# A change to a kernel

A Trainium2 kernel in raw Bass. Each change is traced through the code before it is run; then its result is given, and at the end why.

## The inputs

From the reference program:

~~~python
kernel_name = 'mk_decoder_preln_d2_seqx_r4_6cd10b'
~~~

The reference program's inputs, by name, type and shape:

~~~text
x: float32 [32, 112, 256]
ctx_1024: float32 [32, 375, 256]
mask_1x1xSxS2_if1: int32 [1, 1, 112, 375]
mask_BxS2_bf1: bool [32, 375]
L0_attn_W_in: float32 [256, 1024]
L0_attn_dw_kernel: float32 [4, 512]
L0_attn_pw_kernel: float32 [512, 512]
L0_attn_conv_bias: float32 [512]
L0_attn_W_x: float32 [512, 32]
L0_attn_W_dt: float32 [16, 512]
L0_attn_b_dt: float32 [512]
L0_attn_A_log: float32 [512, 8]
L0_attn_D: float32 [512]
L0_attn_W_out: float32 [512, 256]
L0_xattn_wq: float32 [256, 256]
L0_xattn_bq: float32 [256]
L0_xattn_wk: float32 [256, 256]
L0_xattn_bk: float32 [256]
L0_xattn_wv: float32 [256, 256]
L0_xattn_bv: float32 [256]
L0_xattn_wo: float32 [256, 256]
L0_xattn_bo: float32 [256]
L0_ffn_Wg: float32 [256, 8]
L0_ffn_We: float32 [256, 256]
L0_ffn_be: float32 [256]
L1_attn_w_qkv: float32 [768, 256]
L1_attn_w_conv1: float32 [256]
L1_xattn_Wq: float32 [256, 256]
L1_xattn_Wk: float32 [256, 256]
L1_xattn_Wv: float32 [256, 256]
L1_xattn_Wo: float32 [256, 256]
L1_xattn_bo: float32 [256]
L1_ffn_q_w: float32 [256, 256]
L1_ffn_q_b: float32 [256]
L1_ffn_k_w: float32 [256, 128]
L1_ffn_k_b: float32 [128]
L1_ffn_v_w: float32 [256, 128]
L1_ffn_v_b: float32 [128]
L1_ffn_o_w: float32 [256, 256]
L1_ffn_o_b: float32 [256]
L1_ffn_router_w: float32 [256, 8]
L1_ffn_router_b: float32 [8]
L1_ffn_w1: float32 [8, 256, 512]
L1_ffn_b1: float32 [8, 512]
L1_ffn_w2: float32 [8, 512, 256]
L1_ffn_b2: float32 [8, 256]
~~~

## The kernel

This version passes the check below. Parts that the changes do not touch are left out, as marked.

~~~python
from contextlib import ExitStack
import numpy as np
import concourse.bass as bass
from concourse import mybir
F32 = mybir.dt.float32
BF16 = mybir.dt.bfloat16
ALU = mybir.AluOpType
ACT = mybir.ActivationFunctionType
AX_X = mybir.AxisListType.X
B, S, D = 32, 112, 256
SK = 375
KC, KP = 3, 125
# ... lines 13 to 32 left out
def reuse(eng, sem, count):
    if not (isinstance(count, int) and count <= 0):
        eng.wait_ge(sem, count)
# ... lines 36 to 79 left out
def mamba(nc, keep, name, w):
    G = 4
    GROUPS = B // G
    T = G * S
# ... lines 84 to 88 left out
    with ExitStack() as stack:
# ... lines 90 to 274 left out
        def _(act):
# ... lines 276 to 278 left out
            def read_rows(g):
# ... lines 280 to 282 left out
                for c in range(DC):
                    act.activation(normed_t[:, c, :], front(g, c)[:, 0:T], ACT.Copy).then_inc(front_read[c % 2], 1)
            def read_inner_half(g):
                reuse(act, mixed_ready, STEPS * g)
                for m in range(IC):
                    act.activation(padded[:, m, :, TAPS - 1:], front(g, 2 + m)[:, 0:T].rearrange("p (b s) -> p b s", b=G),
                                   ACT.Copy).then_inc(front_read[m % 2], 1)
# ... lines 290 to 299 left out
            def skip(g):
                reuse(act, gated, g)
                for c in range(IC):
                    last = act.activation(skip_term[:, c, :], inner[:, c, :], ACT.Copy, scale=skip_w[:, c:c + 1])
                last.then_inc(skip_ready, 1)
            def read_low(g):
                act.wait_ge(row_done[0], use_of_low(g) + 1)
                reuse(act, split, 5 * g)
                act.activation(low[:, :], row_bank[0][0:LOW, 0:T], ACT.Copy).then_inc(row_read[0], 1)
            def stack_parts(g):
                for k in range(2):
                    reuse(act, row_done[k], use_of_row(g - 1, k, N))
                for k, (part, made) in enumerate(((part1, 1), (part2, 3), (rest2, 4))):
                    act.wait_ge(split, 5 * g + made)
                    act.activation(low_parts[k * LOW:(k + 1) * LOW, :], part[:, :], ACT.Copy).then_inc(stacked, 1)
# ... lines 315 to 352 left out
            act.activation(own_row[:, :, :], own_row_f32[:, :, :], ACT.Copy).then_inc(setup, 1)
# ... lines 354 to 453 left out
def attention_queries(nc, keep, name, queries_t, wo, out_bias, w_q, w_o, b_q, b_v, b_o):
    G = 4
    GROUPS = B // G
    T = G * S
    with ExitStack() as stack:
# ... lines 459 to 465 left out
        turn_bank = [[psum(f"turn_bank{n}{c}", [128, 512]) for c in range(DC)] for n in range(2)]
# ... lines 467 to 470 left out
        normed_ready, turned, turned_read = sem("normed_ready"), sem("turned"), sem("turned_read")
# ... lines 472 to 492 left out
        def _(pe):
            def turn(i):
                n = i % 2
                reuse(pe, turned_read, DC * (i - 1))
                for c in range(DC):
                    for b in range(G):
                        pe.wait_ge(normed_ready, G * i + b + 1)
                        last = pe.transpose(turn_bank[n][c][:, b * S:(b + 1) * S], normed[n][:, b, c * 128:(c + 1) * 128],
                                            keep.ident[0:S, 0:S])
                    last.then_inc(turned, 1)
# ... lines 503 to 525 left out
        def _(act):
            def read_rows(i):
                n = i % 2
                reuse(act, queries_done[DC - 1], i - 1)
                for c in range(DC):
                    act.wait_ge(turned, DC * i + c + 1)
                    act.activation(normed_t[n][:, c, :], turn_bank[n][c][:, 0:T], ACT.Copy).then_inc(turned_read, 1)
            act.wait_ge(loaded, LOADED)
            act.wait_ge(bias_done, 1)
            act.activation(out_bias[:, :], bias_bank[0:S, 0:D], ACT.Copy).then_inc(bias_ready, 1)
            read_rows(0)
            for i in range(GROUPS):
# ... lines 538 to 543 left out
                else:
                    act.activation(out, query_bank[0][:, 0:T], ACT.Copy).then_inc(queries_read[0], 1)
        @block.vector
        def _(dve):
            def rows(i):
                n = i % 2
                reuse(dve, turned, DC * (i - 1))
# ... lines 551 to 564 left out
def attention_heads(nc, keep, name, queries_t, heads_out, ctx_t, w_k, w_v, b_k, head_rows, mask, masked_t, key_mask):
# ... lines 566 to 569 left out
    T = G * S
    LAST = NQ * B
    with ExitStack() as stack:
# ... lines 573 to 579 left out
        values = [sb(f"values{n}", [KP, KC, H, VP]) for n in range(2)]
# ... lines 581 to 585 left out
        probs_t = [sb(f"probs_t{n}", [KP, KC, T]) for n in range(2)]
        sums_t = sb("sums_t", [128, NQ * S])
        inverse = sb("inverse", [S, H])
        if replaced:
            mask_raw = sb("mask_raw", [S, SK], mybir.dt.int32)
            masked_raw = sb("masked_raw", [KP, KC, S], mybir.dt.int32)
            masked = sb("masked", [S, SK])
            masked_on_keys = sb("masked_on_keys", [KP, KC, S])
# ... lines 594 to 604 left out
        turn_bank = [psum(f"turn_bank{n}", [128, 512]) for n in range(2)]
# ... lines 606 to 614 left out
        turned, turned_by_dve, turned_by_act, weighed = (
            sem(n) for n in ("turned", "turned_by_dve", "turned_by_act", "weighed"))
# ... lines 617 to 631 left out
        def live(t, c, lag):
            return not isinstance(t, int) or 0 <= NQ * t + c - lag < LAST
# ... lines 634 to 645 left out
        def _(sp):
# ... lines 647 to 651 left out
            if replaced:
                sp.dma_start(mask_raw[:, :], mask).then_inc(weights_in, 16)
                sp.dma_start(masked_raw[:, :, :], masked_t.rearrange("(c p) s -> p c s", c=KC)).then_inc(weights_in, 16)
# ... lines 655 to 659 left out
            for t in (2, 3):
                sp.wait_ge(proj_done, place(t - 3, "values2") + 1)
                sp.dma_start(context[t % 2][:, :, :], ctx_t[t].rearrange("(c p) k -> p c k", p=128)).then_inc(context_in[t % 2], 16)
            with sp.Fori(2, B // 2) as i:
                for s in range(2):
                    sp.wait_ge(proj_done, place(2 * i + s - 3, "values2") + 1)
                    sp.dma_start(context[s][:, :, :],
                                 ctx_t[bass.ds(2 * i + s, 1)].rearrange("o (c p) k -> p (o c) k", p=128)
                                 ).then_inc(context_in[s], 16)
        @block.gpsimd
        def _(pool):
            def add_key_mask(t, s):
                reuse(pool, key_mask_added, t - 1)
                reuse(pool, max_ready, H * (t - 1))
                pool.tensor_copy(key_row[:, s, :], mask_raw[:, bass.ds(t, 1), :].rearrange("p o k -> p (o k)")
                                 ).then_inc(key_row_ready, 1)
                pool.wait_ge(key_row_ready, t + 1)
                pool.sem_inc(key_mask_started, 1)
                pool.tensor_scalar(added[s][:, :], key_row[:, s, :], -1.0, 1e10, ALU.add, ALU.mult).then_inc(key_mask_added, 1)
            def spread_queries(t, s):
                reuse(pool, scores_done, NQ * (t - 1))
                pool.tensor_tensor(queries[s][:, :, :, :],
                                   queries_t[:, :, bass.ds(t, 1), :].rearrange("p m o q -> p m (o q)").unsqueeze(2).broadcast_to([128, DC, 2, S]),
                                   own_head[:, :].unsqueeze(1).unsqueeze(3).broadcast_to([128, DC, 2, S]), ALU.mult).then_inc(queries_ready, 1)
            def weigh_masked(t, s):
                pool.wait_ge(masked_exp_ready, t + 1)
                first = isinstance(t, int) and t == 0
                pool.wait_ge(proj_read, place(t, "masked_values" if first else "sums") + 1)
                pool.tensor_tensor(masked_part[:, :, :], masked_values[s][:, :, :],
                                   masked_exp[:, :].unsqueeze(2).broadcast_to([S, H, VW]), ALU.mult).then_inc(masked_part_ready, 1)
            def row_of(t, s):
                if has(t + 1):
                    if not replaced:
                        add_key_mask(t + 1, 1 - s)
                    spread_queries(t + 1, 1 - s)
                if replaced and has(t - 1):
                    weigh_masked(t - 1, 1 - s)
            pool.wait_ge(weights_in, N_WEIGHTS)
            if replaced:
                pool.tensor_scalar(masked[:, :], mask_raw[:, :], 0.0, None, ALU.is_equal).then_inc(masks, 1)
                pool.tensor_scalar(masked_on_keys[:, :, :], masked_raw[:, :, :], 0.0, None, ALU.is_equal).then_inc(masks, 1)
                pool.wait_ge(masks, 1)
                pool.tensor_scalar(added[0][:, :], masked[:, :], -BIG, None, ALU.mult).then_inc(masks, 1)
            all_rows(pool, row_of)
        @block.tensor
        def _(pe):
            def project(t, s, what):
                pe.wait_ge(proj_read, place(t, what)) if not (isinstance(t, int) and t < 0 and what == "keys0") else None
                if what == "masked_values":
                    for kc in range(KC):
                        last = pe.matmul(proj_bank[0:S, 0:H * VW], masked_on_keys[:, kc, :], values[s][:, kc, :, 0:VW],
                                         start=kc == 0, stop=kc == KC - 1)
                elif what in ("keys0", "keys1"):
                    m = int(what == "keys1")
                    if m == 0:
                        pe.wait_ge(context_in[1 - s], 8 * (t + 1 - (1 - s)) + 16)
                    for c in range(DC):
                        last = pe.matmul(proj_bank[:, 0:SK], wk[:, c, m * 128:(m + 1) * 128], context[1 - s][:, c, :],
                                         start=c == 0, stop=c == DC - 1)
                elif what in ("values01", "values2"):
                    for j, kc in enumerate((0, 1) if what == "values01" else (2,)):
                        for c in range(DC):
                            last = pe.matmul(proj_bank[0:KP, j * D:(j + 1) * D], context[1 - s][:, c, kc * KP:(kc + 1) * KP],
                                             wv[:, c, :], start=c == 0, stop=c == DC - 1)
                else:
                    pe.wait_ge(sums_ready, t)
                    for c in range(NQ):
                        last = pe.transpose(proj_bank[0:S, c * 128:(c + 1) * 128], sums_t[:, c * S:(c + 1) * S], keep.ident[:, :])
                last.then_inc(proj_done, 1)
            def score(t, s, c):
                q = NQ * t + c
                if c == 0:
                    pe.wait_ge(queries_ready, t + 1)
                    pe.wait_ge(proj_read, place(t - 1, "keys1") + 1)
                reuse(pe, max_ready, G * q)
                m, j = c // 2, c % 2
                for g in range(G):
                    band = slice(32 * g, 32 * (g + 1))
                    last = pe.matmul(score_bank[g][0:S, 0:SK], queries[s][band, m, j, :], keys[s][band, m, :], start=True, stop=True)
                last.then_inc(scores_done, 1)
# ... lines 740 to 750 stand in the diff
                last.then_inc(turned, 1)
            def weigh(q, t, s, c):
                par = c % 2
# ... lines 754 to 761 stand in the diff
                                         probs_t[par][:, kc, g * S:(g + 1) * S], start=kc == 0, stop=kc == KC - 1)
                last.then_inc(weighed, 1)
            def row_of(t, s):
                for c in range(NQ):
                    q = NQ * t + c
                    if live(t, c, 3):
                        back = t - 1 if c < 3 else t
                        weigh(q - 3, back, (1 - s) if c < 3 else s, (c + 1) % NQ)
                    if c == 0 and replaced and has(t):
                        project(t, s, "masked_values")
                    if c == 3 and has(t - 1):
                        project(t, s, "values2") if has(t + 1) else None
                    if live(t, c, 2):
                        turn(q - 2, c % 2, 0)
                        turn(q - 2, c % 2, 1)
                    if has(t + 1):
                        if c == 3 and not has(t - 1):
                            project(t, s, "values2")
                        if c < 3:
                            project(t, s, ("keys0", "keys1", "values01")[c])
                    if c == 3 and has(t - 1):
                        project(t, s, "sums")
                    if live(t, c, 2):
                        turn(q - 2, c % 2, 2)
                    if live(t, c, -1):
                        forward = t if c < 3 else t + 1
                        score(forward, s if c < 3 else 1 - s, (c + 1) % NQ)
            pe.wait_ge(weights_in, N_WEIGHTS)
            pe.wait_ge(constants, 2)
            if replaced:
                pe.wait_ge(masks, 3)
            all_rows(pe, row_of)
        @block.vector
        def _(dve):
            def add_mask_and_max(q, t, s, par, g):
                if g == 0:
                    if not replaced:
                        dve.wait_ge(key_mask_added, t + 1)
                    dve.wait_ge(scores_done, q + 1)
                    reuse(dve, probs_ready, G * (q - 1))
                    dve.sem_inc(max_started, 1)
                dve.tensor_tensor_reduce(scores[par][:, g, :], score_bank[g][0:S, 0:SK], added[s][:, :], 1.0, -BIG,
                                         ALU.add, ALU.max, row_max[par][:, g:g + 1]).then_inc(max_ready, 1)
            def negate_max(q, t, s, c, par):
                dve.wait_ge(max_ready, G * (q + 1))
                if replaced and c == 0:
# ... lines 808 to 818 stand in the diff
                    dve.wait_ge(masked_part_ready, t + 1)
                    dve.tensor_tensor(heads_sum[:, :, :], sums_psum[:, :, 0:VW], masked_part[:, :, :], ALU.add).then_inc(proj_read, 1)
                    dve.wait_ge(proj_read, place(row_t, "sums") + 1)
                    total = heads_sum
                else:
                    total = sums_psum
                dve.reciprocal(inverse[:, :], total[:, :, DK]).then_inc(inverse_ready, 1)
                dve.wait_ge(inverse_ready, t + 1)
                last = dve.tensor_tensor(heads_out[:, bass.ds(t, 1), :].rearrange("p o (h v) -> p (o h) v", h=H), total[:, :, 0:DK],
                                         inverse[:, :].unsqueeze(2).broadcast_to([S, H, DK]), ALU.mult)
                if not replaced:
                    last.then_inc(proj_read, 1)
            def row_of(t, s):
                for c in range(NQ):
                    q = NQ * t + c
                    par = c % 2
                    if live(t, c, 0):
# ... lines 836 to 850 stand in the diff
                dve.wait_ge(masks, 3)
                dve.reduce_max(any_masked[:, :], masked[:, :], AX_X).then_inc(constants, 1)
                dve.wait_ge(constants, 3)
                dve.tensor_scalar(any_masked[:, :], any_masked[:, :], -1.0, BIG, ALU.add, ALU.mult).then_inc(constants, 1)
                dve.wait_ge(constants, 4)
                dve.tensor_scalar(floor[:, :], any_masked[:, :], -1e-9, None, ALU.add).then_inc(constants, 1)
            else:
                dve.memset(floor[:, :], -BIG).then_inc(constants, 1)
            dve.wait_ge(constants, 5 if replaced else 3)
            all_rows(dve, row_of)
        @block.scalar
        def _(act):
            def read_projection(t, s, what):
                act.wait_ge(proj_done, place(t, what) + 1)
                if what == "masked_values":
                    reuse(act, masked_part_ready, t - 1)
                    act.activation(masked_values[s][:, :, :].rearrange("p h v -> p (h v)"), proj_bank[0:S, 0:H * VW],
                                   ACT.Copy).then_inc(proj_read, 1)
                elif what in ("keys0", "keys1"):
                    m = int(what == "keys1")
                    reuse(act, scores_done, NQ * t)
                    if b_k is not None:
                        act.activation(keys[1 - s][:, m, :], proj_bank[:, 0:SK], ACT.Identity, bias=bk[:, m:m + 1]).then_inc(proj_read, 1)
                    else:
                        act.activation(keys[1 - s][:, m, :], proj_bank[:, 0:SK], ACT.Copy).then_inc(proj_read, 1)
                else:
                    reuse(act, weighed, NQ * t)
                    if what == "values01":
                        act.activation(values[1 - s][:, 0:2, :, 0:DK], proj_bank[0:KP, 0:2 * D].rearrange("p (c h v) -> p c h v", c=2, h=H),
                                       ACT.Copy).then_inc(proj_read, 1)
                    else:
                        act.activation(values[1 - s][:, 2, :, 0:DK], proj_bank[0:KP, 0:D].rearrange("p (h v) -> p h v", h=H),
                                       ACT.Copy).then_inc(proj_read, 1)
            def exponentials(q, t, s, c, g):
                par = c % 2
                if g == 0:
                    act.wait_ge(negmax_ready, q + 1)
# ... lines 888 to 897 stand in the diff
                act.activation(masked_exp[:, :], negmax[s][:, :], ACT.Exp, bias=keep.masked_score[0:S, :]).then_inc(masked_exp_ready, 1)
            def read_sums(t):
                act.wait_ge(weighed, NQ * (t + 1))
                reuse(act, proj_done, place(t, "sums") + 1) if not (isinstance(t, int) and t < 1) else None
                act.activation(sums_t[:, :], sums_bank[:, 0:NQ * S], ACT.Copy).then_inc(sums_ready, 1)
            def row_of(t, s):
                for c in range(NQ):
                    q = NQ * t + c
                    back, back_s, back_c = (t, s, c - 1) if c > 0 else (t - 1, 1 - s, NQ - 1)
                    if c == 0 and replaced and has(t):
                        read_projection(t, s, "masked_values")
                    if live(t, c, 1):
# ... lines 910 to 919 stand in the diff
                        masked_exponentials(t - 1, 1 - s)
                    if c == 2 and has(t - 1):
                        read_sums(t - 1)
            act.wait_ge(weights_in, N_WEIGHTS)
            all_rows(act, row_of)
def attention_output(nc, keep, name, heads_out, wo, out_bias):
    G = 4
    GROUPS = B // G
    T = G * S
    with ExitStack() as stack:
        scope = Scope(nc, stack, name)
        sb, psum, sem = scope.sb, scope.psum, scope.sem
        heads_t = [sb(f"heads_t{n}", [128, DC, T]) for n in range(2)]
        turn_bank = [[psum(f"turn_bank{n}{c}", [128, 512]) for c in range(DC)] for n in range(2)]
        out_bank = [psum(f"out_bank{n}", [128, 512]) for n in range(4)]
        turned, turned_read, out_done, out_read = (sem(n) for n in ("turned", "turned_read", "out_done", "out_read"))
        block = stack.enter_context(nc.Block())
        @block.tensor
        def _(pe):
            def turn(i):
                n = i % 2
                reuse(pe, turned_read, DC * (i - 1))
                for c in range(DC):
                    for b in range(G):
                        last = pe.transpose(turn_bank[n][c][:, b * S:(b + 1) * S], heads_out[:, G * i + b, c * 128:(c + 1) * 128],
                                            keep.ident[0:S, 0:S])
                    last.then_inc(turned, 1)
            def project(i):
                n = i % 2
                pe.wait_ge(turned_read, DC * (i + 1))
                for half in range(2):
                    u = 2 * i + half
                    reuse(pe, out_read, u - 3)
                    for k in range(2):
                        b = 2 * half + k
                        for c in range(DC):
                            last = pe.matmul(out_bank[u % 4][0:S, k * D:(k + 1) * D], heads_t[n][:, c, b * S:(b + 1) * S], wo[:, c, :],
                                             start=c == 0, stop=c == DC - 1)
                    last.then_inc(out_done, 1)
            turn(0)
            for i in range(GROUPS):
                if i + 1 < GROUPS:
                    turn(i + 1)
                project(i)
        @block.scalar
        def _(act):
            for i in range(GROUPS):
                n = i % 2
                reuse(act, out_done, 2 * (i - 1))
                for c in range(DC):
                    act.wait_ge(turned, DC * i + c + 1)
                    act.activation(heads_t[n][:, c, :], turn_bank[n][c][:, 0:T], ACT.Copy).then_inc(turned_read, 1)
        @block.vector
        def _(dve):
            for u in range(2 * GROUPS):
                dve.wait_ge(out_done, u + 1)
                rows = keep.x[:, 2 * u:2 * u + 2, :]
                dve.tensor_tensor(rows, out_bank[u % 4][0:S, :].rearrange("p (b d) -> p b d", b=2), rows, ALU.add).then_inc(out_read, 1)
                dve.wait_ge(out_read, u + 1)
                for b in (2 * u, 2 * u + 1):
                    dve.bn_stats(keep.stats[:, b, :], keep.x[:, b, :])
def switch_ffn(nc, keep, name, w):
    E = 8
    CAP = B * S // E
    G = 4
    with ExitStack() as stack:
        scope = Scope(nc, stack, name)
        sb, psum, sem = scope.sb, scope.psum, scope.sem
        gate_w, expert_w, expert_b = sb("gate_w", [128, DC, E]), sb("expert_w", [128, DC, D]), sb("expert_b", [1, D])
        upto, ones, preference = sb("upto", [S, S]), sb("ones", [S, S]), sb("preference", [S, E])
        normed = sb("normed", [S, G, D])
        normed_t = sb("normed_t", [128, G, DC, S])
        expert_out = sb("expert_out", [S, B, D])
        logits = sb("logits", [S, B, E])
        shifted, exps, chosen = sb("shifted", [S, B, E]), sb("exps", [S, B, E]), sb("chosen", [S, B, E])
        kept, before_here = sb("kept", [S, B, E]), sb("before_here", [S, B + 1, E])
        top, total, gate, weight = sb("top", [S, B]), sb("total", [S, B]), sb("gate", [S, B]), sb("weight", [S, B])
        turn_bank = [psum(f"turn_bank{n}", [128, 512]) for n in range(G)]
        rows_bank = [psum(f"rows_bank{n}", [128, 512]) for n in range(G)]
        loaded, ones_ready = sem("loaded"), sem("ones_ready")
        normed_ready, turned, turned_read = sem("normed_ready"), sem("turned"), sem("turned_read")
        rows_done, logits_read, expert_read = sem("rows_done"), sem("logits_read"), sem("expert_read")
        gating = sem("gating")
        exps_ready, places_done = sem("exps_ready"), sem("places_done")
        updated = sem("updated")
        block = stack.enter_context(nc.Block())
# ... lines 1006 to 1012 left out
        def _(pe):
            def step(i):
                for s in range(G):
# ... lines 1016 to 1018 left out
                    for c in range(DC):
                        last = pe.transpose(turn_bank[s][:, c * S:(c + 1) * S], normed[:, s, c * 128:(c + 1) * 128],
                                            keep.ident[0:S, 0:S])
                    last.then_inc(turned, 1)
# ... lines 1023 to 1047 left out
        def _(act):
            def step(i):
                for s in range(G):
                    t = G * i + s
                    act.wait_ge(turned, t + 1)
                    reuse(act, rows_done, t + 1 - G)
                    act.activation(normed_t[:, s, :, :].rearrange("p c s -> p (c s)"), turn_bank[s][:, 0:DC * S],
                                   ACT.Copy).then_inc(turned_read, 1)
                for s in range(G):
# ... lines 1057 to 1059 left out
                    act.activation(row(expert_out, t), rows_bank[s][0:S, D:2 * D], ACT.Copy).then_inc(expert_read, 1)
# ... lines 1061 to 1066 left out
        def _(dve):
            def step(i):
                for s in range(G):
                    t = G * i + s
                    reuse(dve, turned, t + 1 - G)
# ... lines 1072 to 1125 left out
def agent_attention(nc, keep, name, w):
    G = 4
    with ExitStack() as stack:
# ... lines 1129 to 1147 left out
        normed_ready, turned, turned_read = sem("normed_ready"), sem("turned"), sem("turned_read")
# ... lines 1149 to 1163 left out
        def _(pe):
            def turn(n, i, s):
# ... lines 1166 to 1171 left out
                last.then_inc(turned, 1)
# ... lines 1173 to 1254 left out
        def _(act):
            def read_turned(n, i, s):
                t = n * B + G * i + s
                act.wait_ge(turned, t + 1)
                if n == 0:
                    reuse(act, agent_done, t + 1 - G)
                else:
                    act.wait_ge(agent_done, B)
                    reuse(act, scores_done, G * i + s + 1 - G)
                act.activation(normed_t[:, s, :, :].rearrange("p c s -> p (c s)"), bank_a[s][:, 0:DC * S],
                               ACT.Copy).then_inc(turned_read, 1)
            def first_pass(i):
                for s in range(G):
                    read_turned(0, i, s)
                for s in range(G):
# ... lines 1270 to 1272 left out
                    act.activation(agent[:, s:s + 1], bank_b[s][0:S, 0:1], ACT.Copy, scale=float(D) ** -0.5).then_inc(agent_ready, 1)
                for s in range(G):
                    t = G * i + s
                    act.wait_ge(token_sum_done, t + 1)
                    act.activation(agents[:, bass.ds(t, 1)], agent[:, s:s + 1], ACT.Copy)
                    act.activation(token_sum[:, :, bass.ds(t, 1)].rearrange("p c o -> p (c o)"), bank_b[s][:, 8:8 + DC],
                                   ACT.Copy).then_inc(token_sum_read, 1)
            def second_pass(i):
                for s in range(G):
                    read_turned(1, i, s)
                for s in range(G):
                    t = G * i + s
                    act.wait_ge(scores_done, t + 1)
                    act.activation(token_scores[:, bass.ds(t, 1)], bank_b[s][0:S, 0:1], ACT.Copy).then_inc(scores_read, 1)
            def third_pass(i):
                for s in range(G):
# ... lines 1289 to 1291 left out
                    act.activation(gathered[:, s, :], bank_a[s][:, 0:DC], ACT.Copy).then_inc(gather_read, 1)
            act.wait_ge(agent_w_done, 1)
            act.activation(agent_w[:, :], bank_a[0][:, 0:DC], ACT.Copy).then_inc(agent_w_ready, 1)
# ... lines 1295 to 1300 left out
            act.activation(key_probs_t[:, :, :].rearrange("p c b -> p (c b)"), bank_a[1][:, 0:DC * B], ACT.Copy).then_inc(act_step, 1)
            act.wait_ge(pe_step, 3)
            act.activation(channel_w[:, :, :].rearrange("p c b -> p (c b)"), bank_a[2][:, 0:DC * B], ACT.Copy).then_inc(act_step, 1)
# ... lines 1304 to 1309 left out
            act.activation(token_weights[:, :], bank_a[1][0:S, 0:B], ACT.Copy).then_inc(act_step, 1)
# ... lines 1311 to 1316 left out
        def _(dve):
            def rows_in(n, i, s):
# ... lines 1319 to 1321 left out
                elif n == 1:
                    if isinstance(i, int):
                        dve.wait_ge(token_sum_done, B)
                    reuse(dve, turned, t + 1 - G)
                else:
                    if isinstance(i, int):
                        dve.wait_ge(turned, 2 * B)
# ... lines 1329 to 1380 left out
def latent_attention(nc, keep, name, w, latent_t, combine):
# ... lines 1382 to 1385 left out
    with ExitStack() as stack:
# ... lines 1387 to 1400 left out
        shifted, probs, probs_t = sb("shifted", [S, 2, 4, S]), sb("probs", [S, 2, 4, S]), sb("probs_t", [S, 2, 4, S])
# ... lines 1402 to 1408 left out
        turn_bank = [psum(f"turn_bank{n}", [128, 512]) for n in range(2)]
# ... lines 1410 to 1415 left out
        normed_ready, turned, turned_read, residual_added = (sem(n) for n in ("normed_ready", "turned", "turned_read", "residual_added"))
# ... lines 1417 to 1422 left out
        scores_done, max_ready, shifted_ready, probs_ready, probs_turned, probs_t_ready, weighed = (
            sem(n) for n in ("scores_done", "max_ready", "shifted_ready", "probs_ready", "probs_turned", "probs_t_ready", "weighed"))
# ... lines 1425 to 1468 left out
        def _(pe):
# ... lines 1470 to 1477 left out
            def turn(t, j):
# ... lines 1479 to 1481 left out
                for r in range(4):
                    last = pe.transpose(turn_bank[j % 2][0:S, r * S:(r + 1) * S], probs[:, j % 2, r, :], keep.ident[0:S, 0:S])
                last.then_inc(probs_turned, 1)
            def weigh(t, s, j):
# ... lines 1486 to 1490 left out
                for r in range(4):
                    last = pe.matmul(heads_psum[s][:, 4 * j + r, :], probs_t[:, j % 2, r, :], values[:, s, 4 * j + r, :],
                                     start=True, stop=True)
                last.then_inc(weighed, 1)
            def turn_rows(t, s):
# ... lines 1496 to 1499 left out
                last.then_inc(turned, 1)
# ... lines 1501 to 1558 left out
        def _(act):
# ... lines 1560 to 1564 left out
            def read_probs(t, j):
                n = QUADS * t + j
                act.wait_ge(probs_turned, n + 1)
                reuse(act, weighed, n - 1)
                act.activation(probs_t[:, j % 2, :, :].rearrange("p r s -> p (r s)"), turn_bank[j % 2][0:S, 0:4 * S],
                               ACT.Copy).then_inc(probs_t_ready, 1)
            def read_rows(t, s):
                act.wait_ge(turned, t + 1)
                reuse(act, qkv_done, t - 1)
                act.activation(normed_t[:, s, :, :].rearrange("p c s -> p (c s)"), qkv_bank[s][:, 0:DC * S], ACT.Copy).then_inc(turned_read, 1)
# ... lines 1575 to 1580 left out
            def read_heads(t, s):
                act.wait_ge(heads_turned, t + 1)
                reuse(act, latent_done, t - 1)
                act.activation(heads_t[:, s, :], heads_t_psum[s], ACT.Copy).then_inc(heads_t_ready, 1)
# ... lines 1585 to 1617 left out
        def _(dve):
# ... lines 1619 to 1627 left out
            def rows(t, s):
                reuse(dve, turned, t - 1)
# ... lines 1630 to 1633 left out
            def read_values(t, s):
                dve.wait_ge(queries_ready, t + 1)
                reuse(dve, weighed, QUADS * (t - 1))
                dve.tensor_tensor(values[:, s, :, 0:KPH], qkv_bank[s][0:S, 256:256 + LAT].rearrange("p (h v) -> p h v", h=H),
                                  bv[:, :].rearrange("p (h v) -> p h v", h=H), ALU.add).then_inc(values_ready, 1)
            def divide_heads(t, s):
                dve.wait_ge(weighed, QUADS * (t + 1))
# ... lines 1641 to 1720 left out
def experts(nc, keep, name, w, latent_t, combine):
    E, G = 8, 4
    GROUPS = B // G
    T = G * S
    F = 512
    FC = F // 128
    with ExitStack() as stack:
# ... lines 1728 to 1791 left out
        def _(act):
# ... lines 1793 to 1801 left out
            def group(g):
                gelu(g, 0)
                act.wait_ge(combine_turned, g + 1)
                for b in range(G):
                    last = act.activation(combine_t[:, b, :], out_bank[b][0:E, D:D + S], ACT.Copy)
# ... lines 1807 to 1935 left out
~~~

## The check

Each version is built for the chip and then run in the instruction-level simulator with its race detector on. The run must end, and the outputs must be finite and agree with the reference within bounds. A version can fail by a data race, a semaphore race, a deadlock, NaN or inf, wrong values, a read of memory that it has not written, or a refusal by the build. The simulator fills memory that was never written with NaN and refuses most reads of bytes that still belong to an earlier tile. The race detector takes semaphore waits and drains, with what follows from them, as order. Queue order serves between TensorE's matmuls and transposes, except in the row-tile case below; on another engine it does not order a compute instruction's write after an earlier compute instruction's read, whatever the distance. It also counts as data races, when nothing orders them, two engines on one PSUM bank and 32-partition quadrant, reads included; two matmuls from different row tiles of one tiling mode into one bank and quadrant; and two Pool instructions in which different Q7 cores both read or both write the same 16 partitions, the cores being counted from each operand's start partition. A wait on an engine's compute instruction covers its earlier compute instructions. Most reads of SBUF or PSUM bytes last written under another tensor's name are refused, padding included.

## Change 1, to the kernel above

~~~diff
--- before.py
+++ after.py
@@ -740,11 +740,11 @@
             def turn(q, par, kc):
                 if kc == 0:
                     pe.wait_ge(probs_ready, G * (q + 1))
-                    reuse(pe, turned_by_act, q)
+                    reuse(pe, turned_by_act, 2 * q - 1)
                 elif kc == 1:
-                    reuse(pe, turned_by_dve, 2 * q)
+                    reuse(pe, turned_by_act, 2 * q)
                 else:
-                    pe.wait_ge(turned_by_dve, 2 * q + 1)
+                    pe.wait_ge(turned_by_dve, q + 1)
                 for g in range(G):
                     last = pe.transpose(turn_bank[(par + kc) % 2][0:KP, g * S:(g + 1) * S],
                                         probs[par][:, g, kc * KP:(kc + 1) * KP], keep.ident[0:S, 0:S])
@@ -754,8 +754,8 @@
                 if c == 0:
                     reuse(pe, sums_ready, t)
                     pe.wait_ge(proj_read, place(t - 1, "values2") + 1)
-                pe.wait_ge(turned_by_dve, 2 * (q + 1))
-                pe.wait_ge(turned_by_act, q + 1)
+                pe.wait_ge(turned_by_dve, q + 1)
+                pe.wait_ge(turned_by_act, 2 * (q + 1))
                 for kc in range(KC):
                     for g in range(G):
                         last = pe.matmul(sums_bank[32 * g:32 * (g + 1), c * S:(c + 1) * S], values[s][:, kc, G * c + g, :],
@@ -808,11 +808,10 @@
                     reuse(dve, masked_exp_ready, t - 1)
                 dve.tensor_scalar(negmax[s][:, G * c:G * (c + 1)], row_max[par][:, :], floor[:, :], -1.0,
                                   ALU.max, ALU.mult).then_inc(negmax_ready, 1)
-            def read_turned(q, par, kc):
-                dve.wait_ge(turned, KC * q + kc + 1)
-                if kc == 0:
-                    reuse(dve, weighed, q - 1)
-                dve.tensor_copy(probs_t[par][:, kc, :], turn_bank[(par + kc) % 2][0:KP, 0:T]).then_inc(turned_by_dve, 1)
+            def read_turned(q, par):
+                dve.wait_ge(turned, KC * q + 1)
+                reuse(dve, weighed, q - 1)
+                dve.tensor_copy(probs_t[par][:, 0, :], turn_bank[par][0:KP, 0:T]).then_inc(turned_by_dve, 1)
             def divide(t, row_t):
                 dve.wait_ge(proj_done, place(row_t, "sums") + 1)
                 if replaced:
@@ -836,15 +835,13 @@
                         add_mask_and_max(q, t, s, par, 0)
                         add_mask_and_max(q, t, s, par, 1)
                     if live(t, c, 2):
-                        read_turned(q - 2, par, 0)
+                        read_turned(q - 2, par)
                     if live(t, c, 0):
                         add_mask_and_max(q, t, s, par, 2)
                         add_mask_and_max(q, t, s, par, 3)
                         negate_max(q, t, s, c, par)
                     if c == 3 and has(t - 1):
                         divide(t - 1, t)
-                    if live(t, c, 2):
-                        read_turned(q - 2, par, 2)
             for s in range(2):
                 dve.memset(values[s][:, :, :, :], 1.0).then_inc(constants, 1)
             if replaced:
@@ -888,10 +885,11 @@
                     reuse(act, turned, KC * (q - 1))
                 act.activation(probs[par][:, g, :], scores[par][:, g, :], ACT.Exp,
                                bias=negmax[s][:, G * c + g:G * c + g + 1]).then_inc(probs_ready, 1)
-            def read_turned(q, par):
-                act.wait_ge(turned, KC * q + 2)
-                reuse(act, weighed, q - 1)
-                act.activation(probs_t[par][:, 1, :], turn_bank[(par + 1) % 2][0:KP, 0:T], ACT.Copy).then_inc(turned_by_act, 1)
+            def read_turned(q, par, kc):
+                act.wait_ge(turned, KC * q + kc + 1)
+                if kc == 1:
+                    reuse(act, weighed, q - 1)
+                act.activation(probs_t[par][:, kc, :], turn_bank[(par + kc) % 2][0:KP, 0:T], ACT.Copy).then_inc(turned_by_act, 1)
             def masked_exponentials(t, s):
                 act.wait_ge(negmax_ready, NQ * (t + 1))
                 reuse(act, masked_part_ready, t)
@@ -910,10 +908,12 @@
                         exponentials(q - 1, back, back_s, back_c, 0)
                         exponentials(q - 1, back, back_s, back_c, 1)
                     if live(t, c, 2):
-                        read_turned(q - 2, c % 2)
+                        read_turned(q - 2, c % 2, 1)
                     if live(t, c, 1):
                         exponentials(q - 1, back, back_s, back_c, 2)
                         exponentials(q - 1, back, back_s, back_c, 3)
+                    if live(t, c, 2):
+                        read_turned(q - 2, c % 2, 2)
                     if has(t + 1):
                         read_projection(t, s, ("keys0", "keys1", "values01", "values2")[c])
                     if c == 1 and replaced and has(t - 1):
~~~

### Trace

1. The diff, in its order.
 - PE `turn`: the three reuse waits change on `turned_by_act` and `turned_by_dve`, guarding `turn_bank[(par + kc) % 2]`.
 - PE `weigh`: the counts become `q + 1` on `turned_by_dve` and `2 * (q + 1)` on `turned_by_act`, guarding `probs_t[par]`.
 - DVE `read_turned`: only chunk 0 is read now, from `turn_bank[par]` into `probs_t[par][:, 0, :]`.
 - DVE `row_of`: the chunk 2 call after `divide` is removed.
 - ACT `read_turned`: it takes `kc`, with the `weighed` wait at `kc == 1` only.
 - ACT `row_of`: chunk 1 is read between the exponentials. Chunk 2 is read after them and before `read_projection`.

2. Bank reuse in `turn`. Is each wait aimed at the last reader of the bank? For q=0 the banks are 0,1,0; for q=1 they are 1,0,1; so the bank is (3q+kc) mod 2. Chunk 0 of q reuses the bank of chunk 1 of q-1. ACT has then made 2(q-1)+1 = 2q-1 increments, which is the count written. Chunk 1 reuses the bank of chunk 2 of q-1, which is ACT count 2q. Chunk 2 reuses the bank of chunk 0 of the same q, which is DVE count q+1. For q=0 the counts -1 and 0 are skipped by `reuse`. For q=5 they are 9, 10 and 6. All three are exact.

3. `weigh(q)` reads three chunks of `probs_t[par]`. DVE gives one increment per q and ACT gives two, so q+1 and 2(q+1) cover all of them. For q=0 the values are 1 and 2.

4. The write of `probs_t[par][:, 2, :]` on ACT has no `weighed` wait of its own. Can it overrun `weigh(q-2)`? ACT waited for `weighed` at q-1 just before chunk 1 of the same q, and chunk 2 comes later on the same queue. That wait covers it.

5. Operands. ACT reads PSUM `turn_bank` rows 0:KP (125 partitions, 4G·S/4 = 448 fp32 columns) and writes SBUF, as it already did for chunk 1. `probs[par]` is overwritten by `exponentials(q)` only after `turned` reaches 3(q-1), which includes chunk 2 of q-2. That line is in the unchanged context and still holds.

6. Order of work, ACT against PE, at an ordinary step c<3. PE does `weigh(q-3)`, turn 0, turn 1, the projection of this c, turn 2 and the score. ACT does exponentials 0 and 1, the chunk 1 read, exponentials 2 and 3, the chunk 2 read, then `read_projection`. The chunk 2 read waits for `turned >= 3(q-2)+3`, hence for PE to pass the projection of this c. That projection waits on `proj_read` for the projection before it, which ACT read at the end of the previous c. At c=0 the projection before `keys0` is either the masked values, read by ACT at the start of the step, or `sums`, read by DVE in the previous row, or, without masked values and where the previous row has no `sums`, `values2`, read by ACT at the end of the previous row. No cycle is found here.

7. Step c=3 at t=0. `has(-1)` is false, so PE does turn 0, turn 1, `values2`, turn 2. `values2` needs `values01` read, which ACT did at c=2. Turn 2 follows with no wait on the reading of `values2`. ACT then passes its chunk 2 read and reads `values2`. The step closes.

8. Step c=3 at t=1, with `has(0)` and `has(2)` true; q=7, so the turned unit is q-2=5. PE runs `project(t, s, "values2") if has(t + 1) else None`, then `turn(5, 1, 0)` and `turn(5, 1, 1)`, then `project(t, s, "sums")`, and only after it `turn(5, 1, 2)`. Before the two projections, `turned` is 15; after turns 0 and 1 it is 17. Their waits can be met: `probs_ready >= 24` comes from exponentials of q=5, done by ACT at q=6, and `turned_by_act >= 9` and `>= 10` come from q=4, done by ACT at q=6.

9. What does `project(1, s, "sums")` wait for? Its first line is `pe.wait_ge(proj_read, place(t, what))`. The body of `place` is left out. Its uses fix its meaning: `place(t, what)` before a projection and `place(t, what) + 1` after it, so it is the number of projections ahead. All share the single `proj_bank`, and `values2` has just been written there. So `sums` needs the increment made by the reader of `values2`.

10. Who reads `values2`? Only ACT, through `read_projection(t, s, ("keys0", "keys1", "values01", "values2")[c])` at c=3. In the changed ACT order this comes after `read_turned(q - 2, c % 2, 2)`, whose first line is `act.wait_ge(turned, KC * q + kc + 1)`, with q=5 and kc=2: `turned >= 18`.

11. Is there another source for the eighteenth `turned`? Only `last.then_inc(turned, 1)` at the end of each `turn` raises it, and the next one on PE is turn 2 of unit 5, behind `sums`. PE holds at `sums` for ACT's `values2` read, and ACT holds at `turned >= 18` for turn 2. Neither can move. Earlier the chunk 2 read was on DVE, after `divide`, which itself waits for `sums`; ACT reached `values2` without needing turn 2. The move put that need ahead of the `values2` read.

12. DVE cannot help: `divide(0, 1)` waits `proj_done >= place(1, "sums") + 1`, so it stops too. The cycle is independent of `replaced`, since `values2` and `sums` appear in both forms, and timing does not alter it.

13. Weighing. The semaphore counts and bank reuse are all exact, and no race shows in rows before t=1. The one fault is the circular wait at t=1, c=3, met on every schedule: PE waits for ACT's read of `values2`, and ACT waits for PE's third turn. The forecast is a deadlock.

Verdict before the run: it deadlocks (chance of passing: 3 in 100).

### Result

The version deadlocked.

~~~text
DeadlockException: Deadlock detected!
simulate(): machine quiescent with 6 timeline(s) still parked — deadlock:
  Core 0: PE waits for ACT, ACT waits for PE.
  The program has branches, so an instruction said to be still to come may never run.
  Core 0: PE is stuck at I-2838 (EventSemaphore, just before kernel.py:727): xa0_h_proj_read (Sem110) is 13 and must be >= 14. ACT I-4296 (Activation, kernel.py:879) would add 1, but comes 2 instructions after I-4293, where ACT is stuck; 22 more instructions would add to it.
  Core 0: ACT is stuck at I-4293 (Activation, kernel.py:892): xa0_h_turned (Sem117) is 17 and must be >= 18. PE I-2847 (Matmult, kernel.py:749) would add 1, but comes 8 instructions after I-2838, where PE is stuck; 54 more instructions would add to it.
  Core 0: DVE is stuck at I-3826 (EventSemaphore, just before kernel.py:819): xa0_h_proj_done (Sem109) is 14 and must be >= 15. PE I-2842 (Matmult, kernel.py:727) would add 1, but comes 4 instructions after I-2838, where PE is stuck; 21 more instructions would add to it.
  Core 0: PL is stuck at I-12486 (FusedRegOps, just before kernel.py:688): xa0_h_masked_exp_ready (Sem122) is 1 and must be >= 2. ACT I-4369 (Activation, kernel.py:896) would add 1, but comes 37 instructions after I-4293, where ACT is stuck; 4 more instructions would add to it.
  Core 0: SP is stuck at I-12483 (FusedRegOps, just before kernel.py:666): xa0_h_proj_done (Sem109) is 14 and must be >= 20. PE I-2842 (Matmult, kernel.py:727) would add 1, but comes 4 instructions after I-2838, where PE is stuck; 21 more instructions would add to it.
~~~

## Trying a fix

Steps 9 to 11 found this cycle. PE at I-2838 is the `sums` projection with `proj_read` 13 of 14, the missing increment being ACT I-4296; ACT at I-4293 is the chunk 2 read with `turned` 17 of 18, the missing increment being PE I-2847.

~~~diff
--- before.py
+++ after.py
@@ -913,8 +913,8 @@
                         exponentials(q - 1, back, back_s, back_c, 2)
                         exponentials(q - 1, back, back_s, back_c, 3)
+                    if has(t + 1):
+                        read_projection(t, s, ("keys0", "keys1", "values01", "values2")[c])
                     if live(t, c, 2):
                         read_turned(q - 2, c % 2, 2)
-                    if has(t + 1):
-                        read_projection(t, s, ("keys0", "keys1", "values01", "values2")[c])
                     if c == 1 and replaced and has(t - 1):
                         masked_exponentials(t - 1, 1 - s)
~~~

ACT now reads `values2` before it needs turn 2, so `sums` and then that turn can proceed. At every c the projection ACT reads precedes turn 2 on PE, so no reverse cycle forms. ACT's order of increments on each semaphore is unchanged, and the `weighed` wait at chunk 1 still precedes chunk 2. The remaining risk is a race in later rows that the deadlock hid; the bank and buffer waits recounted show none. Chance of passing: 94 in 100.

The patched version passed the check.

The run confirms that the cycle is gone and that no second fault shows in the simulator; the patched version was not run on a chip. The patch cures the fault, since ACT's projection read no longer waits for turn 2. Chunk 2 stays on ACT. Given up is chunk 2's place ahead of `read_projection`, at every c and not just at c=3, where the cycle stood. The printed code shows another place to break this cycle: PE could issue the third turn ahead of `sums`. That was not run.

## Why change 1 failed

The deciding rule comes from the code and the message: each in-order stream waits for an increment that stands later in the other.

Before the change, ACT's own chunk read asked for `KC * q + 2`, which turn 1 supplies ahead of `sums`. Chunk 2 was read on DVE after `divide`, so ACT's `values2` read did not depend on turn 2.

A chip would hang too. The Trainium skill's "Debugging Trainium Hangs" lists unsatisfiable semaphore waits as a cause of hangs; not run on a chip.

The trace in hindsight. The forecast was right. Steps 8 to 11 decided it. Step 12 also holds: DVE is parked in `divide`. Step 9 inferred the left-out body of `place` from its uses; the message agrees with the inference, since it names ACT's projection read as an instruction that would make the missing `proj_read` increment. The patched version's pass in the simulator supports the counts of steps 2 to 4, which it leaves alone.

To carry over. When an instruction with a wait moves ahead of one that another engine waits for, list both queues for each kind of step, the boundary cases included, and look for a wait on each side that only the other's later instruction meets. Here the step was c=3 with both `has(t - 1)` and `has(t + 1)`, where PE issues a second projection before its third turn.
